# A change to a kernel

A Trainium2 kernel in raw Bass. Each change is traced through the code before it is run; then its result is given, and at the end why.

## The inputs

From the reference program:

~~~python
kernel_name = 'mk_audio_tower_d1_tok_audfeat4096_r4_b67b80'
~~~

The reference program's inputs, by name, type and shape:

~~~text
x: float32 [32, 256, 256]
L0_tok_W_proj: float32 [1024, 1024]
L0_tok_b_proj: float32 [1024]
L0_tok_ln_g: float32 [1024]
L0_tok_ln_b: float32 [1024]
L0_tok_W_wgen: float32 [1024, 40]
L0_tok_b_wgen: float32 [40]
L0_tok_W_ff: float32 [1024, 1024]
L0_tok_b_ff: float32 [1024]
L0_attn_w_qkv: float32 [1536, 1024]
L0_attn_b_qkv: float32 [1536]
L0_attn_w_o: float32 [1024, 512]
L0_attn_b_o: float32 [1024]
L0_ffn_up: float32 [16, 64, 256]
L0_ffn_down: float32 [16, 256, 64]
L0_ffn_perm: int32 [1024]
~~~

## The kernel

This version passes the check below. Parts that the changes do not touch are left out, as marked.

~~~python
import concourse.bass as bass
from concourse import mybir
from contextlib import ExitStack
BATCH, FRAMES, CHANNELS, STRIDE = 32, 256, 256, 4
SEQ = FRAMES // STRIDE
D = CHANNELS * STRIDE
TOKENS = BATCH * SEQ
P = 128
KB = D // P
N = 512
CH = TOKENS // N
TILES = N // P
TAPS, CONV_HEADS = 5, 8
LOGITS = TAPS * CONV_HEADS
PART = 512
HEAD = 64
PAIRS = PART // P
# ... lines 18 to 21 left out
B_PROJ, LN_G, LN_B, B_FF, B_O, B_Q, B_K, B_V, B_GEN = 0, 8, 16, 24, 32, 40, 44, 48, 52
VECS = 53
UNITS = TILES * CONV_HEADS
ROW = P + TAPS - 1
BAND = SEQ * (ROW + 1) + SEQ
def audio_tower(nc, x_t, w_proj, w_ff, w_gen, w_qkv_t, w_o_t, up, down, vecs, perm, *outs):
# ... lines 28 to 34 left out
    band_s = nc.dram_tensor("band_s", [CH, UNITS * BAND], F32, kind="Internal").ap()
    ctx = ExitStack()
    with ctx:
        base = (nc.sbuf_base + 63) // 64 * 64
        def place(name, shape, dt, at):
            return nc.alloc_sbuf_tensor_at(name, shape, dt, offset=base + at)
        def sem(name):
            return ctx.enter_context(nc.semaphore(name))
        KIB = 1024
        R1, R2, CONST = 0, 64 * KIB, 128 * KIB
        STAGE = CONST + 7 * KIB
        LNT = STAGE + 8 * KIB
        E = LNT + 10 * KIB
        ident = place("ident", [P, P], F32, CONST)
        fold = place("fold", [P, LOGITS], F32, CONST + 1792)
        mean_w = place("mean_w", [P, P], F32, CONST + 512)
# ... lines 51 to 65 left out
        stage = place("stage", [P, 4, N], F32, STAGE)
        wg_raw = place("wg_raw", [P, KB, LOGITS], F32, LNT + 6 * KIB)
        wgs = place("wgs", [P, KB, LOGITS], F32, LNT + 8 * KIB)
        c_bc = place("c_bc", [P, LOGITS], F32, CONST + 6688)
        ccol = place("ccol", [P, 1], F32, CONST + 6848)
        diagc = place("diagc", [P, LOGITS], F32, CONST + 6880)
        acc = place("acc", [P, N], F32, LNT)
# ... lines 73 to 78 stand in the diff
        xa_l = place("xa_l", [P, KB, N], F32R, E + 16 * KIB)
        xs = place("xs", [P, KB, N], F32, R2)
        ho = place("ho", [P, KB, N], F32, R2 + 16 * KIB)
        zero = place("zero", [P, UNITS * BAND // P], F32, R2 + 48 * KIB)
        mean_t = place("mean_t", [P, N], F32, E + 52 * KIB)
        db0 = place("db0", [P, KB, N], F32, R2 + 32 * KIB)
# ... lines 85 to 87 left out
        db_late = place("db_late", [P, KB, N], F32, R1)
# ... lines 89 to 93 left out
        ar = place("ar", [P, 2, N // 2], F32, E + 8 * KIB)
# ... lines 95 to 101 left out
        fo = [place(f"fo{i}", [P, N], F32, at)
              for i, at in enumerate((E + 50 * KIB, E + 52 * KIB, LNT + 2 * KIB, LNT + 4 * KIB))]
        sq0 = place("sq0", [P, 2, N], F32, E + 32 * KIB)
        dc = place("dc", [P, KB, N], F32, R1 + 16 * KIB)
# ... lines 106 to 115 stand in the diff
        pr = place("pr", [P, 2, N // 2], F32, E + 40 * KIB)
        pt = place("pt", [P, 2, N // 2], F32, E + 44 * KIB)
# ... lines 118 to 123 stand in the diff
        vs0 = place("vs0", [P, PAIRS, N], F32, LNT)
        h2 = [place(f"h2_{i}", [P, KB, N], F32, E + 32 * i * KIB) for i in range(2)]
        up_f = place("up_f", [P, KB, FF_MID], F32, R1)
        dn_f = place("dn_f", [P, KB * FFB, FF_IN], F32, R1 + 32 * KIB)
        gt = [place(f"gt{i}", [P, FFB, N], F32, at) for i, at in enumerate((R2, R1 + 40 * KIB))]
# ... lines 129 to 131 left out
        dd = place("dd", [P, KB, N], F32, R2 + 48 * KIB)
        mtd = [place(f"mtd{i}", [P, N], F32, at) for i, at in enumerate((E + 48 * KIB, R2 + 8 * KIB))]
        rtd = [place(f"rtd{i}", [P, N], F32, at) for i, at in enumerate((E + 50 * KIB, R2 + 10 * KIB))]
        bank = [ctx.enter_context(nc.psum_tensor(f"bank{i}", [P, N], F32)) for i in range(8)]
# ... lines 136 to 154 stand in the diff
        sm5, exp5, skewed = (sem(s) for s in ("sm5", "exp5", "skewed"))
        band_ld = [[sem(f"band_ld{n}{i}") for i in range(2)] for n in range(2)]
        yt_mm, at_mm, yt_ev, ar_ev = (
            sem(s) for s in ("yt_mm", "at_mm", "yt_ev", "ar_ev"))
        cv_mm, cv_hi, cv_lo, ff_mm, ff_ev, ff_add = (
            sem(s) for s in ("cv_mm", "cv_hi", "cv_lo", "ff_mm", "ff_ev", "ff_add"))
        res_ld = [sem(f"res_ld{i}") for i in range(2)]
        fo_st = [sem(f"fo_st{i}") for i in range(4)]
        c_ld, xc_sc, xc_hi, xc_lo, xc_used = (sem(s) for s in ("c_ld", "xc_sc", "xc_hi", "xc_lo", "xc_used"))
        v_mm, v_ev, qk_mm, q_ev, k_ev = (
            sem(s) for s in ("v_mm", "v_ev", "qk_mm", "q_ev", "k_ev"))
        s_mm, s_masked, s_max, s_sub, s_exp, s_sum, s_rec, s_norm = (
            sem(s) for s in ("s_mm", "s_masked", "s_max", "s_sub", "s_exp", "s_sum", "s_rec", "s_norm"))
        pt_mm, pt_ev, pv_mm, vo_ev, vo_st = (
            sem(s) for s in ("pt_mm", "pt_ev", "pv_mm", "vo_ev", "vo_st"))
        vs_ld, vs_hi, vs_lo, vs_used, o_mm, o_ev = (
            sem(s) for s in ("vs_ld", "vs_hi", "vs_lo", "vs_used", "o_mm", "o_ev"))
        o_ld = [[sem(f"o_ld{i}{g}") for g in range(2)] for i in range(2)]
# ... lines 173 to 193 left out
        def weight_units():
            units = []
            for half in range(2):
                for k in range(KB):
                    cols = slice(half * N, half * N + N)
                    units.append((w_proj[k * P:(k + 1) * P, cols], wp_h[:, k, cols], wp_l[:, k, cols], "v"))
            for half in range(2):
                for k in range(KB):
# ... lines 202 to 216 stand in the diff
        lo_before = [[sum(1 for u in units[:n] if u[3] == who) for n in range(len(units) + 1)] for who in "vg"]
        def one_seq(x, s):
            return x.rearrange("p (t s q) -> p s t q", s=2, q=SEQ)[:, s]
        def cv_out(n, h, s):
            return bank[cv_banks(n, h)[s]][:, 0:N // 2].rearrange("p (t q) -> p t q", q=SEQ)
        def wait_units(e, upto):
            if lo_before[0][upto]:
# ... lines 224 to 246 stand in the diff
        def split3(pe, o, w_hl, x_hl, start, stop):
            (wh, wl), (xh, xl) = w_hl, x_hl
# ... lines 249 to 251 left out
        def ln_sum_pool(g, L, blk):
            g.tensor_tensor(acc[:, :], blk(0), blk(1), ALU.add).then_inc(ln_sum, 1)
            for k in range(2, KB):
                since(g, ln_sum, L, 7, k - 1)
                g.tensor_tensor(acc[:, :], acc[:, :], blk(k), ALU.add).then_inc(ln_sum, 1)
        def ln_mean_pe(pe, L):
            since(pe, ln_sum, L, 7, 7)
            since(pe, ln_std, L - 1, 1, 1)
            pe.matmul(bank[LN_BANK][:, :], mean_w[:, :], acc[:, :], start=True, stop=True).then_inc(ln_mean, 1)
        def ln_center_dve(v, L, k, src, dst):
            if k == 0:
                since(v, ln_mean, L, 1, 1)
            v.tensor_tensor(dst, src, bank[LN_BANK][:, :], ALU.subtract).then_inc(ln_d, 1)
        def ln_square_act(act, L, k, d):
            since(act, ln_d, L, 8, k + 1)
            if k >= 2:
                since(act, ln_vac, L, 7, max(1, k - 2))
            act.activation(squares(L)[:, k % 2, :], d, ACT.Square).then_inc(ln_sq, 1)
        def squares(L):
            return sq0 if isinstance(L, int) and L in (CH - 1, CH) else sq
        def ln_var_add(g, L, k):
            since(g, ln_sq, L, 8, k + 1)
            if k > 1:
                since(g, ln_vac, L, 7, k - 1)
            t, at = (sq8, k) if L >= 3 * CH - 2 else (squares(L), k % 2)
            g.tensor_tensor(vacc[:, :], t[:, 0, :] if k == 1 else vacc[:, :], t[:, at, :],
                            ALU.add).then_inc(ln_vac, 1)
        def ln_var_pool(g, L):
            for k in range(1, KB):
                ln_var_add(g, L, k)
# ... lines 282 to 293 left out
        def stat_sum_pool(g, L, k, blk):
            if k > 1:
                since(g, ln_sum, L, 7, k - 1)
            g.tensor_tensor(acc[:, :], blk(0) if k == 1 else acc[:, :], blk(k), ALU.add).then_inc(ln_sum, 1)
        def stat_copy_act(act, L, S):
# ... lines 299 to 301 left out
            act.activation(mean_t[:, :], bank[LN_BANK][:, :], ACT.Copy).then_inc(st_copied, 1)
        def stat_center(e, L, S, k, src):
# ... lines 304 to 307 left out
            elif L < 3 * CH - 2 and k >= 2:
                since(e, ln_vac, L, 7, max(1, k - 2))
            dst = sq8[:, k, :] if L >= 3 * CH - 2 else sq[:, k % 2, :]
            e.tensor_tensor(dst, src, mean_t[:, :], ALU.subtract).then_inc(ln_d, 1)
        def stat_square_act(act, L, k):
# ... lines 313 to 321 stand in the diff
            for t in range(TILES):
                if L < CH:
                    tokens = vacc[:, t * P:(t + 1) * P]
                else:
                    tokens = vacc[:, :].rearrange("q (p t) -> q t p", t=TILES)[:, t, :]
                mm = pe.matmul(bank[b][:, t:t + 1], tokens, mean_w[:, 0:1],
                               start=True, stop=True)
            mm.then_inc(ln_var, 1)
        def stat_std_act(act, L, b=LN_BANK):
# ... lines 331 to 334 left out
            act.activation(rstd4[:, :], bank[b][:, 0:TILES], ACT.Sqrt, bias=eps[:, 0:1]).then_inc(ln_std, 1)
# ... lines 336 to 340 left out
        def _(sp):
# ... lines 342 to 346 left out
                    sp.dma_start(rows[:, :], perm).then_inc(const_ld, 16)
            for k in range(KB):
# ... lines 349 to 355 stand in the diff
            def a_load(c):
                for k in range(KB):
                    sp.wait_ge(a_lo, (c - 1) * KB + k + 1)
                    sp.dma_start(xs[:, k, :], x_t[k * P:(k + 1) * P, c * N:(c + 1) * N]).then_inc(a_ld[k], 16)
            def stat_store(S, i):
                if i == 0:
                    sp.wait_ge(st_copied, S + 1)
                    sp.dma_start(stat_s[S, 0:1, :], mean_t[0:1, :]).then_inc(mean_st, 16)
                else:
                    sp.wait_ge(ln_rstd, S + 1 if S < CH - 1 else S + CH + 2)
                    if S < CH - 1:
                        sp.dma_start(stat_s[S, 1].rearrange("(t p) -> p t", p=P), rstd4[:, :],
                                     allow_slow_non_contiguous=True).then_inc(rstd_st, 16)
                    else:
                        sp.dma_start(stat_s[S, 1].rearrange("(p t) -> p t", t=TILES), rstd4[:, :]).then_inc(rstd_st, 16)
            def a_store(c, g):
                sp.wait_ge(a_ev, c * KB + 4 * g + 4)
                sp.dma_start(h0_s[c, :, g * 4 * N:(g + 1) * 4 * N],
                             ho[:, 4 * g:4 * g + 4, :]).then_inc(a_st[g], 16)
# ... lines 375 to 381 stand in the diff
                sp.dma_start(db[n][:, :, :], h0_s[n]).then_inc(b_ld[n], 16)
                if n < CH - 1:
                    sp.wait_ge(mean_st, 16 * (n + 1))
                    sp.wait_ge(rstd_st, 16 * (n + 1))
                    if n > 0:
                        sp.wait_ge(y_scaled, KB * n)
                    sp.dma_start(mt[:, :], stat_s[n, 0].partition_broadcast(P)).then_inc(b_ld[n], 16)
# ... lines 389 to 407 stand in the diff
                dst = band0 if n == 0 else band
                for i in range(2):
                    part = slice(i * UNITS // 4, (i + 1) * UNITS // 4)
                    for a in range(2):
                        sp.dma_start(dst[a * SEQ:(a + 1) * SEQ, part, :], src[a][:, part, :])\
                          .then_inc(band_ld[n % 2][i], 16)
            for c in range(CH):
                if c + 1 < CH:
                    a_load(c + 1)
# ... lines 417 to 435 stand in the diff
                if 8 * c + m >= 2:
                    sp.wait_ge(ff_add, 8 * c + m - 1)
# ... lines 438 to 449 left out
            for c in range(CH):
                if c == 1:
                    b_load(2)
                    band_load(2)
                if c == 2:
                    band_skew(3)
# ... lines 456 to 475 stand in the diff
                elif c == 1:
                    sp.wait_ge(qk_mm, 8 * CH)
# ... lines 478 to 481 left out
            def h2_load(c):
                if c == 0:
                    sp.wait_ge(qk_mm, 8 * CH)
                elif c == 1:
                    sp.wait_ge(pv_mm, PAIRS * CH)
                else:
                    sp.wait_ge(ln_d, 8 * (2 * CH + c - 1))
# ... lines 489 to 494 left out
                sp.wait_ge(vo_ev, 8 * c + 2 * m + 2)
                sp.dma_start(vals_s[c, :, m * N:(m + 1) * N], vo[:, :]).then_inc(vo_st, 16)
# ... lines 497 to 503 stand in the diff
                        c_load(c + 2)
# ... lines 505 to 511 stand in the diff
            h2_load(1)
            for i in range(4):
# ... lines 514 to 519 left out
            def d_stat_load(n):
                sp.wait_ge(mean_st, 16 * (CH + n))
                sp.wait_ge(rstd_st, 16 * (CH + n))
# ... lines 523 to 552 left out
        def _(g):
# ... lines 554 to 572 left out
            g.memset(zero[:, :], 0.0).then_inc(zero_ok, 1)
            def a_sum(c, ks):
                for k in ks:
                    since(g, a_ev, c, 8, k + 1)
                    stat_sum_pool(g, c, k, lambda i: ho[:, i, :])
            g.wait_ge(masks_ok, 15)
# ... lines 579 to 584 stand in the diff
            def b_add(c, m):
                since(g, ff_ev, c, 8, m + 1)
                since(g, res_ld[m % 2], c, 64, 16 * (m // 2 + 1))
                g.tensor_tensor(fo[m % 4][:, :], fo[m % 4][:, :], res[:, m % 2, :], ALU.add).then_inc(ff_add, 1)
            def c_sum(n):
                since(g, c_ld, n, 16, 16)
# ... lines 591 to 598 stand in the diff
            for m in range(6):
                b_add(CH - 2, m)
            c_sum(0)
            for m in range(6, KB):
                b_add(CH - 2, m)
# ... lines 604 to 664 left out
        def _(act):
# ... lines 666 to 707 left out
            def y_base(n, k):
                since(act, y_scaled, n, 8, k + 1)
                act.activation(db[n][:, k, :], db[n][:, k, :], ACT.Identity,
                               bias=vec[:, LN_B + k:LN_B + k + 1]).then_inc(y_b, 1)
# ... lines 712 to 748 left out
            for u in range(U_FF, U_FF + 4):
                unit_hi(act, u)
            for h in range(CONV_HEADS + 1):
                if h < CONV_HEADS:
# ... lines 753 to 764 stand in the diff
                    last = lambda e: None
# ... lines 766 to 768 left out
            def xc_high(n, k):
                since(act, xc_sc, n, 8, k + 1)
                released(act, n - 1, k, KB, xc_used, qk_mm)
                act.activation(xc_h[:, k, :], dc[:, k, :], ACT.Copy).then_inc(xc_hi, 1)
# ... lines 773 to 778 stand in the diff
                    act.wait_ge(mean_st, 16 * (CH - 1))
# ... lines 780 to 788 left out
                if not ahead:
                    c_squares(0)
# ... lines 791 to 804 stand in the diff
                    c_std(0)
                    for k in range(KB):
# ... lines 807 to 812 stand in the diff
                    if h == CONV_HEADS:
# ... lines 814 to 819 stand in the diff
            b_step(CH - 1, False)
# ... lines 821 to 829 left out
            def c_pt(c, m, b=PT_BANK):
                since(act, pt_mm, c, PAIRS, m + 1)
                since(act, pv_mm, c, PAIRS, m)
                act.activation(pt[:, :, :], bank[b][:, :].rearrange("p (j n) -> p j n", j=2), ACT.Copy).then_inc(pt_ev, 1)
            def c_vals(c, m, banks=PV_BANK):
                since(act, pv_mm, c, PAIRS, m + 1)
                since(act, vo_st, c, 64, 16 * m)
                for s in range(2):
# ... lines 838 to 844 stand in the diff
                    since(act, v_mm, c, 4, t + 1)
                    since(act, pv_mm, c - 1, PAIRS, PAIRS)
                    act.activation(vv[:, t, :], bank[t][:, :], ACT.Copy).then_inc(v_ev, 1)
            def vs_high(c, ks):
                for k in ks:
                    since(act, vs_ld, c, 16, 16)
                    released(act, c - 1, k, PAIRS, vs_used, o_mm)
# ... lines 852 to 863 stand in the diff
                if ahead and later:
                    c_squares(c + 1)
# ... lines 866 to 872 stand in the diff
                        unit_hi(act, u)
                    vs_high(0, range(PAIRS))
                if ahead:
# ... lines 876 to 930 left out
        def _(v):
# ... lines 932 to 1023 left out
                        a_low(c + 1, k)
            y_prep(0)
# ... lines 1026 to 1032 stand in the diff
                    ins = v.tensor_tensor(one_seq(cv_l[:, h, :], s), cv_out(n, h, s),
                                          one_seq(cv_h[:, h, :].bitcast(F32), s), ALU.subtract)
                ins.then_inc(cv_lo, 1)
            for h in range(CONV_HEADS + 1):
                if h < CONV_HEADS:
# ... lines 1038 to 1056 stand in the diff
                    for k in range(KB):
                        v.tensor_tensor(db_late[:, k, :], db_late[:, k, :], rstd[:, :], ALU.mult).then_inc(xh_sc, 1)
                        if k > 0:
                            y_low(CH - 1, k - 1, db_late)
                    y_low(CH - 1, KB - 1, db_late)
# ... lines 1062 to 1078 left out
            def xc_low(n, k):
                since(v, xc_hi, n, 8, k + 1)
                since(v, xc_sc, n, 8, k + 1)
                v.tensor_tensor(xc_l[:, k, :], dc[:, k, :], xc_h[:, k, :].bitcast(F32),
                                ALU.subtract).then_inc(xc_lo, 1)
# ... lines 1084 to 1125 left out
            def o_low(c, ks):
                for k in ks:
                    since(v, vs_hi, c, 4, k + 1)
                    src = vs0 if c == 0 else vs
                    v.tensor_tensor(vs_l[:, k, :], src[:, k, :], vs_h[:, k, :].bitcast(F32),
                                    ALU.subtract).then_inc(vs_lo, 1)
            def c_step(c, ahead):
                later = not (isinstance(c, int) and c == 0)
# ... lines 1134 to 1143 left out
                else:
                    o_low(0, range(PAIRS))
                c_qk(c, 2)
# ... lines 1147 to 1155 stand in the diff
                    c_qk(c + 1, 0)
            chunks(v, 0, CH - 1, lambda c: c_step(c, True))
            c_step(CH - 1, False)
            def o_evac(c, ms):
                for m in ms:
                    v.wait_ge(o_ld[c % 2][m // 4], 16 * (c // 2 + 1))
                    v.wait_ge(o_mm, 8 * c + m + 1)
                    v.scalar_tensor_tensor(out=h2[c % 2][:, m, :], in0=bank[m][:, :],
                                           scalar=vec[:, B_O + m:B_O + m + 1], in1=h2[c % 2][:, m, :],
                                           op0=ALU.add, op1=ALU.add).then_inc(o_ev, 1)
            def o_sum(c):
                for m in range(SUM_SPLIT, KB):
                    v.wait_ge(o_ev, 8 * c + m + 1)
                    v.wait_ge(ln_sum, 7 * (2 * CH + c) + m - 1)
                    v.tensor_tensor(acc[:, :], acc[:, :], h2[c % 2][:, m, :], ALU.add).then_inc(ln_sum, 1)
# ... lines 1171 to 1222 left out
        def _(pe):
            def a_group(c, g, k):
# ... lines 1225 to 1234 left out
                for m in ms:
                    cols = slice(m * P, (m + 1) * P)
                    mm = split3(pe, bank[m][:, :], (wp_h[:, k, cols], wp_l[:, k, cols]),
# ... lines 1238 to 1242 left out
            def gate_weights():
# ... lines 1244 to 1247 left out
                for k in range(KB):
                    mm = pe.matmul(bank[7][0:LOGITS, 64:65], wg_raw[:, k, :], vec[:, LN_B + k:LN_B + k + 1],
# ... lines 1250 to 1276 left out
            def gate_block(n, k):
                since(pe, yr_lo, n, 8, k + 1)
                if k == 0 and n < CH - 1:
                    pe.wait_ge(a_ev, 8 * (n + 1))
                if k == 0 and n == CH - 1:
                    pe.wait_ge(ff_ev, 8)
                for whole in (True, False) if k == 0 else (False, True):
                    if whole:
                        mm = pe.matmul(bank[7][0:2 * LOGITS, :], wg[:, k, :, :], yr_h[:, k % 2, :],
                                       start=k == 0, stop=k == KB - 1)
                    else:
                        mm = pe.matmul(bank[7][0:LOGITS, :], wg[:, k, 0, :], yr_l[:, k % 2, :],
                                       start=False, stop=False)
                mm.then_inc(yr_used, 1)
            def gate_turn(n):
                since(pe, lg_ev, n, 1, 1)
                for t in range(TILES):
                    mm = pe.matmul(bank[7][:, t * LOGITS:(t + 1) * LOGITS],
# ... lines 1295 to 1305 stand in the diff
                    pe.wait_ge(yt_ev, 8 * n + h - 1)
                y, b = db[n], band0 if n == 0 else band
                for t in range(TILES):
                    mm = pe.transpose(bank[YT_BANKS[h % 2]][:, t * P:(t + 1) * P], y[:, h, t * P:(t + 1) * P],
                                      ident[:, :])
# ... lines 1311 to 1326 stand in the diff
                else:
                    pe.wait_ge(cv_lo, 8 * n + h)
                since(pe, yt_ev, n, 8, h + 1)
                since(pe, ar_ev, n, 8, h + 1)
                halves = [slice(SEQ * i, SEQ * i + SEQ) for i in range(2)]
                for t in range(TILES):
                    for f in range(2):
                        col = t * P + f * SEQ
                        for s in range(2):
                            mm = pe.matmul(bank[cv_banks(n, h)[s]][halves[f], t * SEQ:(t + 1) * SEQ],
                                           yt[halves[s], h % 2, col:col + SEQ],
                                           ar[halves[s], h % 2, t * SEQ:(t + 1) * SEQ], start=True, stop=True)
                mm.then_inc(cv_mm, 1)
            def ff_group(c, g, k):
# ... lines 1341 to 1343 left out
                if isinstance(c, int) and c == 0 and g < 2:
                    wait_units(pe, U_FF + KB * g + k + 1)
                for m in ms:
                    cols = slice(m * P, (m + 1) * P)
                    mm = split3(pe, bank[m][:, :], (wf_h[:, k, cols], wf_l[:, k, cols]),
# ... lines 1349 to 1359 stand in the diff
                    if not ahead and i == 1:
                        pe.wait_ge(ff_ev, 8 * (CH - 1))
                        ln_mean_pe(pe, CH)
                    if not ahead and i == 9:
                        ln_var_pe(pe, CH)
                    ff_group(c, i // KB, i % KB)
                    if c == 1 and 0 <= i - 5 < KB:
                        gate_block(LATE, i - 5)
                    if c == 1 and i == 14:
# ... lines 1369 to 1377 stand in the diff
                    pe.wait_ge(ff_ev, 8 * c)
                else:
# ... lines 1380 to 1388 left out
            turn(0, 0)
            for h in range(CONV_HEADS):
# ... lines 1391 to 1402 stand in the diff
                else:
                    since(pe, q_ev, c, 4, 1)
                    since(pe, k_ev, c, 4, 1)
                for k in range(KB):
                    since(pe, xc_lo, c, 8, k + 1)
                    if isinstance(c, int) and c == 0:
                        wait_units(pe, U_V + k + 1)
                    if beside and k == 4:
                        beside()
                    for t in ts:
                        cols = slice(t * P, (t + 1) * P)
                        mm = split3(pe, bank[t][:, :], (xc_h[:, k, cols], xc_l[:, k, cols]),
                                    (wv_h[:, k, :], wv_l[:, k, :]), k == 0, k == KB - 1)
                        if k == KB - 1:
# ... lines 1417 to 1422 stand in the diff
                    since(pe, q_ev, c - 1, 4, 4)
                    since(pe, k_ev, c - 1, 4, 4)
                cols = slice(m * P, (m + 1) * P)
                for k in range(KB):
                    if m == 0:
                        since(pe, xc_lo, c, 8, k + 1)
                        if first:
                            wait_units(pe, U_QK + 2 * k + 2)
                    for i, (wh, wl) in enumerate(((wq_h, wq_l), (wk_h, wk_l))):
                        mm = split3(pe, bank[i][:, :], (wh[:, k, cols], wl[:, k, cols]),
                                    (xc_h[:, k, :], xc_l[:, k, :]), k == 0, k == KB - 1)
                        if k == KB - 1:
                            mm.then_inc(qk_mm, 1)
                    if m == PAIRS - 1 and k < KB - 1:
                        mm.then_inc(xc_used, 1)
                    if beside and k == 3:
                        beside()
            def c_scores(c, m):
# ... lines 1441 to 1444 left out
                for u in range(TILES // 2):
                    for s in range(2):
                        for i in range(2):
                            at = (2 * u + i) * P + s * SEQ
                            for j in range(2):
                                mm = pe.matmul(bank[4 + j][halves[i], u * P + s * SEQ:u * P + (s + 1) * SEQ],
# ... lines 1451 to 1454 left out
            def c_turn(c, m, b=PT_BANK):
                for j in range(2):
# ... lines 1457 to 1461 left out
                    for u in range(TILES // 2):
                        at = j * N // 2 + u * P
                        mm = pe.transpose(bank[b][:, at:at + P], pr[:, j, u * P:(u + 1) * P], ident[:, :])
                mm.then_inc(pt_mm, 1)
            def c_mix(c, m, banks=PV_BANK):
# ... lines 1467 to 1470 left out
                for t in range(TILES):
                    for j in range(2):
                        col = m * P + j * HEAD
                        for s in range(2):
                            mm = pe.matmul(bank[banks[s]][halves[j], t * SEQ:(t + 1) * SEQ],
# ... lines 1476 to 1478 left out
            def c_step(c, ahead):
                later = not (isinstance(c, int) and c == 0)
# ... lines 1481 to 1547 left out
            def ff_up(c, a, blk):
# ... lines 1549 to 1551 left out
                cols = slice(blk * P, (blk + 1) * P)
                halves = [slice(FF_IN * j, FF_IN * (j + 1)) for j in range(2)]
                for j, r in enumerate(halves):
                    mm = pe.matmul(bank[2 * blk + j][:, :], up_f[r, a, cols], dd[r, a, :], start=True, stop=True)
# ... lines 1556 to 1570 left out
            for s in range(CH * KB):
# ... lines 1572 to 1578 left out
                    if s == VAR_AT[i]:
                        stat_var_pe(pe, 3 * CH - 2 + i, 2 * CH - 3 + i, FF_VAR_BANK)
# ... lines 1581 to 1587 stand in the diff
VAR_BANK = 3
# ... lines 1589 to 1594 stand in the diff
def kernel(**inputs):
    import numpy as np
# ... lines 1597 to 1599 left out
    def cols(v):
# ... lines 1601 to 1617 left out
    for name, v in arrays.items():
        v = np.ascontiguousarray(v)
        given[name] = v
        args.append(nc.dram_tensor(name, v.shape, mybir.dt.from_np(v.dtype), kind="ExternalInput").ap())
    for c in range(CH):
        args.append(nc.dram_tensor(f"out_{c}", (D, N), mybir.dt.float32, kind="ExternalOutput").ap())
# ... lines 1624 to 1627 left out
~~~

## The check

Each version is built for the chip and then run in the instruction-level simulator with its race detector on. The run must end, and the outputs must be finite and agree with the reference within bounds. A version can fail by a data race, a semaphore race, a deadlock, NaN or inf, wrong values, a read of memory that it has not written, or a refusal by the build. The simulator fills memory that was never written with NaN and refuses most reads of bytes that still belong to an earlier tile.

## Change 1, to the kernel above

~~~diff
--- before.py
+++ after.py
@@ -73,6 +73,7 @@
         sq = place("sq", [P, 2, N], F32, LNT + 2 * KIB)
         vacc = place("vacc", [P, N], F32, LNT + 6 * KIB)
         rstd = place("rstd", [P, N], F32, LNT + 8 * KIB)
+        mean3 = place("mean3", [P, N], F32, LNT + 8 * KIB)
         wp_h = place("wp_h", [P, KB, D], F32R, R1)
         wp_l = place("wp_l", [P, KB, D], F32R, R1 + 32 * KIB)
         xa_h = place("xa_h", [P, KB, N], F32R, E)
@@ -106,10 +107,13 @@
         vv = place("vv", [P, TILES, PART], F32, R1)
         wk_h = place("wk_h", [P, KB, PART], F32R, R1 + 32 * KIB)
         wk_l = place("wk_l", [P, KB, PART], F32R, R1 + 48 * KIB)
-        wv_h = place("wv_h", [P, KB, PART], F32R, R2)
-        wv_l = place("wv_l", [P, KB, PART], F32R, R2 + 16 * KIB)
-        wq_h = place("wq_h", [P, KB, PART], F32R, R2 + 32 * KIB)
-        wq_l = place("wq_l", [P, KB, PART], F32R, R2 + 48 * KIB)
+        wk_r = place("wk_r", [P, KB, PART], F32, R1 + 48 * KIB)
+        wv_l = place("wv_l", [P, KB, PART], F32R, R2)
+        wv_r = place("wv_r", [P, KB, PART], F32, R2)
+        wv_h = place("wv_h", [P, KB, PART], F32R, R2 + 16 * KIB)
+        wq_l = place("wq_l", [P, KB, PART], F32R, R2 + 32 * KIB)
+        wq_r = place("wq_r", [P, KB, PART], F32, R2 + 32 * KIB)
+        wq_h = place("wq_h", [P, KB, PART], F32R, R2 + 48 * KIB)
         xc_h = place("xc_h", [P, KB, N], F32R, E)
         xc_l = place("xc_l", [P, KB, N], F32R, E + 16 * KIB)
         qk = place("qk", [P, 2, N], F32, E + 32 * KIB)
@@ -118,6 +122,7 @@
         vo = place("vo", [P, N], F32, E + 52 * KIB)
         wo_h = place("wo_h", [P, PAIRS, D], F32R, R2)
         wo_l = place("wo_l", [P, PAIRS, D], F32R, R2 + 16 * KIB)
+        wo_r = place("wo_r", [P, PAIRS, D], F32, R2 + 16 * KIB)
         vs_h = place("vs_h", [P, PAIRS, N], F32R, R1 + 16 * KIB)
         vs_l = place("vs_l", [P, PAIRS, N], F32R, R1 + 24 * KIB)
         vs = place("vs", [P, PAIRS, N], F32, E + 16 * KIB)
@@ -136,19 +141,20 @@
         LN_BANK = 6
         const_ld = sem("const_ld")
         masks_ok = sem("masks_ok")
-        stage_ld = [sem(f"stage_ld{i}") for i in range(4)]
+        w_ld = [sem(f"w_ld{i}") for i in range(RAW)]
+        ff_used = sem("ff_used")
         w_hi = sem("w_hi")
         w_lo_v = sem("w_lo_v")
         w_lo_g = sem("w_lo_g")
         wg_ok = sem("wg_ok")
         wg_mm, wg_cent, wg_hi, wg_lo = sem("wg_mm"), sem("wg_cent"), sem("wg_hi"), sem("wg_lo")
-        zero_ok, band_zeroed = sem("zero_ok"), [sem(f"band_zeroed{c}") for c in range(CH)]
+        zero_ok, band_zeroed = sem("zero_ok"), sem("band_zeroed")
         a_ld = [sem(f"a_ld{k}") for k in range(KB)]
         a_hi, a_lo, a_used, a_mm, a_ev = (sem(s) for s in ("a_hi", "a_lo", "a_used", "a_mm", "a_ev"))
         a_st = [sem(f"a_st{g}") for g in range(2)]
         ln_sum, ln_vac, ln_mean, ln_d, ln_sq, ln_var, ln_std, ln_rstd = (
             sem(s) for s in ("ln_sum", "ln_vac", "ln_mean", "ln_d", "ln_sq", "ln_var", "ln_std", "ln_rstd"))
-        st_copied, mean_st, rstd_st = sem("st_copied"), sem("mean_st"), sem("rstd_st")
+        st_copied, mean_st, rstd_st, mean3_ok = sem("st_copied"), sem("mean_st"), sem("rstd_st"), sem("mean3_ok")
         b_ld, y_cent = [sem(f"b_ld{n}") for n in range(CH)], sem("y_cent")
         xh_sc, y_scaled, y_b, yr_hi, yr_lo, yr_used, lg_ev, lgt_mm = (
             sem(s) for s in ("xh_sc", "y_scaled", "y_b", "yr_hi", "yr_lo", "yr_used", "lg_ev", "lgt_mm"))
@@ -202,15 +208,18 @@
                     cols = slice(half * N, half * N + N)
                     units.append((w_ff[k * P:(k + 1) * P, cols], wf_h[:, k, cols], wf_l[:, k, cols], "g"))
             for k in range(KB):
-                units.append((w_qkv_t[k * P:(k + 1) * P, 2 * PART:3 * PART], wv_h[:, k, :], wv_l[:, k, :], "v"))
+                units.append((w_qkv_t[k * P:(k + 1) * P, 2 * PART:3 * PART], wv_h[:, k, :], wv_l[:, k, :], "v",
+                              wv_r[:, k, :], k // 2 + 1))
             for k in range(KB):
-                for col, h, l, who in ((0, wq_h, wq_l, "g" if k < 4 else "v"), (1, wk_h, wk_l, "v")):
+                for col, h, l, who, r, dead in ((0, wq_h, wq_l, "g" if k < 4 else "v", wq_r, k // 2 + 1),
+                                                (1, wk_h, wk_l, "v", wk_r, k + 1)):
                     units.append((w_qkv_t[k * P:(k + 1) * P, col * PART:(col + 1) * PART],
-                                  h[:, k, :], l[:, k, :], who))
+                                  h[:, k, :], l[:, k, :], who, r[:, k, :], dead))
             for half in range(2):
                 for k in range(PAIRS):
                     cols = slice(half * N, half * N + N)
-                    units.append((w_o_t[k * P:(k + 1) * P, cols], wo_h[:, k, cols], wo_l[:, k, cols], "g"))
+                    units.append((w_o_t[k * P:(k + 1) * P, cols], wo_h[:, k, cols], wo_l[:, k, cols], "g",
+                                  wo_r[:, k, cols], None))
             return units
         units = weight_units()
         U_PROJ, U_FF, U_V, U_QK, U_O, U_END = 0, 16, 32, 40, 56, 64
@@ -224,23 +233,42 @@
                 e.wait_ge(w_lo_v, lo_before[0][upto])
             if lo_before[1][upto]:
                 e.wait_ge(w_lo_g, lo_before[1][upto])
+        def raw_load(e, u):
+            src, _, _, _, raw, dead = units[u]
+            if dead is None:
+                e.wait_ge(v_mm, 4 * CH)
+            elif dead == KB:
+                e.wait_ge(ff_mm, 8 * CH)
+            else:
+                e.wait_ge(ff_used, dead)
+            if u - RAW >= U_V:
+                who = 0 if units[u - RAW][3] == "v" else 1
+                e.wait_ge((w_lo_v, w_lo_g)[who], lo_before[who][u - RAW + 1])
+            e.dma_start(raw, src).then_inc(w_ld[(u - U_V) % RAW], 16)
+        def unit_landed(e, u):
+            if u >= U_V:
+                i = (u - U_V) % RAW
+                e.wait_ge(w_ld[i], 16 * ((u - U_V) // RAW + 1 + (U_V // 4 if i < 4 else 0)))
+            else:
+                e.wait_ge(w_ld[u % 4], slot_count(u))
         def unit_load(e, u):
             if u >= 4:
                 who = 0 if units[u - 4][3] == "v" else 1
                 e.wait_ge((w_lo_v, w_lo_g)[who], lo_before[who][u - 3])
             src = units[u][0]
-            e.dma_start(stage[:, u % 4, :], src).then_inc(stage_ld[u % 4], 16)
+            e.dma_start(stage[:, u % 4, :], src).then_inc(w_ld[u % 4], 16)
         def slot_count(u):
             return 16 * (u // 4 + 1)
         def unit_views(u):
-            return stage[:, u % 4, :], units[u][1], units[u][2]
+            raw = units[u][4] if u >= U_V else stage[:, u % 4, :]
+            return raw, units[u][1], units[u][2]
         def unit_hi(act, u):
-            act.wait_ge(stage_ld[u % 4], slot_count(u))
+            unit_landed(act, u)
             st, h, _ = unit_views(u)
             act.activation(h, st, ACT.Copy).then_inc(w_hi, 1)
         def unit_lo(e, u):
             e.wait_ge(w_hi, u + 1)
-            e.wait_ge(stage_ld[u % 4], slot_count(u))
+            unit_landed(e, u)
             st, h, l = unit_views(u)
             e.tensor_tensor(l, st, h.bitcast(F32), ALU.subtract)\
              .then_inc(w_lo_v if units[u][3] == "v" else w_lo_g, 1)
@@ -313,9 +341,9 @@
             since(act, ln_d, L, 8, k + 1)
             d = sq8[:, k, :] if L >= 3 * CH - 2 else sq[:, k % 2, :]
             act.activation(d, d, ACT.Square).then_inc(ln_sq, 1)
-        def stat_mean_pe(pe, L):
+        def stat_mean_pe(pe, L, b=LN_BANK):
             since(pe, ln_sum, L, 7, 7)
-            pe.matmul(bank[LN_BANK][:, :], mean_w[:, :], acc[:, :], start=True, stop=True).then_inc(ln_mean, 1)
+            pe.matmul(bank[b][:, :], mean_w[:, :], acc[:, :], start=True, stop=True).then_inc(ln_mean, 1)
         def stat_var_pe(pe, L, S, b=LN_BANK):
             since(pe, ln_vac, L, 7, 7)
             since(pe, st_copied, S, 1, 1)
@@ -349,7 +377,7 @@
                 unit_load(sp, U_PROJ + KB + k)
             def band_zero(c):
                 sp.wait_ge(zero_ok, 1)
-                sp.dma_start(band_s[c].rearrange("(p n) -> p n", p=P), zero[:, :]).then_inc(band_zeroed[c], 16)
+                sp.dma_start(band_s[c].rearrange("(p n) -> p n", p=P), zero[:, :]).then_inc(band_zeroed, 16)
             band_zero(0)
             for u in range(U_FF, U_FF + 4):
                 unit_load(sp, u)
@@ -375,7 +403,7 @@
             def b_load(n):
                 for g in range(2):
                     sp.wait_ge(a_st[g], 16 * (n + 1))
-                if n in (1, 3):
+                if n == 1:
                     sp.wait_ge(a_mm, CH * KB)
                 elif n == 2:
                     sp.wait_ge(yt_mm, KB * n)
@@ -389,19 +417,16 @@
                     sp.dma_start(rt[:, :], stat_s[n, 1].partition_broadcast(P)).then_inc(b_ld[n], 16)
             def band_skew(n):
                 sp.wait_ge(sm5, n * 8 + 8)
-                sp.wait_ge(band_zeroed[n], 16)
+                sp.wait_ge(band_zeroed, 16 * CH)
                 for s in range(2):
                     dst = band_s[n].rearrange("(u n) -> u n", u=UNITS)[:, s * SEQ:s * SEQ + SEQ * (ROW + 1)]
                     dst = dst.rearrange("u (q n) -> q u n", q=SEQ)[:, :, 0:TAPS]
                     sp.dma_start(dst, wk5[s * SEQ:(s + 1) * SEQ, :, :]).then_inc(skewed, 16)
             def band_load(n):
                 sp.wait_ge(skewed, 32 * (n + 1))
-                if n == 0:
-                    for c in range(CH):
-                        sp.wait_ge(band_zeroed[c], 16)
-                elif n == 1:
+                if n == 1:
                     sp.wait_ge(a_mm, CH * KB)
-                else:
+                elif n > 1:
                     sp.wait_ge(at_mm, n * KB)
                 src = band_s[n].rearrange("(u n) -> u n", u=UNITS)[:, TAPS - 1:TAPS - 1 + SEQ * ROW]
                 src = src.rearrange("(m a) (q n) -> a q m n", a=2, q=SEQ)[:, :, :, 0:P]
@@ -417,19 +442,17 @@
                     band_zero(c + 1)
                 if c == CH - 1:
                     b_load(0)
+                    band_load(0)
                 if c > 0:
                     stat_store(c - 1, 0)
                     stat_store(c - 1, 1)
                     band_skew(c - 1)
-                if c == CH - 1:
-                    band_load(0)
                 a_store(c, 0)
                 a_store(c, 1)
             b_load(1)
             band_load(1)
             for u in range(U_FF + 4, U_FF + 12):
                 unit_load(sp, u)
-            b_load(3)
             for u in range(U_FF + 12, U_V):
                 unit_load(sp, u)
             def res_load(c, m):
@@ -456,20 +479,18 @@
                     band_load(3)
                 res_load(c, 0)
                 res_load(c, 1)
-                if c == CH - 1:
-                    for u in range(U_V, U_V + 4):
-                        unit_load(sp, u)
                 for m in range(KB):
+                    if c == CH - 1:
+                        for u in {4: range(U_V, U_QK), 6: range(U_QK, U_QK + 2), 7: range(U_QK + 2, U_QK + 4)}.get(m, ()):
+                            raw_load(sp, u)
                     ff_store(c, m)
                     if m == 5 and c == CH - 2:
                         c_load(0)
                     if m + 2 < KB:
                         res_load(c, m + 2)
-            for u in range(U_V + 4, U_QK + 8):
-                unit_load(sp, u)
+            for u in range(U_QK + 4, U_O):
+                raw_load(sp, u)
             c_load(1)
-            for u in range(U_QK + 8, U_O):
-                unit_load(sp, u)
             def vs_load(c):
                 if c == 0:
                     sp.wait_ge(xc_sc, 8 * CH)
@@ -497,7 +518,7 @@
             for c in range(CH):
                 if c + 1 == CH:
                     for u in range(U_O, U_O + 4):
-                        unit_load(sp, u)
+                        raw_load(sp, u)
                     vs_load(0)
                 for m in range(PAIRS):
                     if m == PAIRS - 1 and c + 2 < CH:
@@ -505,7 +526,7 @@
                     vo_store(c, m)
                     if c + 1 == CH and m == 0:
                         for u in range(U_O + 4, U_END):
-                            unit_load(sp, u)
+                            raw_load(sp, u)
                     if c + 1 == CH and m == 1:
                             h2_load(0)
             vs_load(1)
@@ -579,6 +600,7 @@
             for c in range(CH - 1):
                 a_sum(c, range(1, KB))
                 ln_var_pool(g, c)
+            a_sum(CH - 1, range(1, KB))
             g.wait_ge(at_mm, 8)
             for u in range(U_FF, U_V):
                 unit_lo(g, u)
@@ -591,8 +613,13 @@
                 ln_sum_pool(g, n + CH, lambda k: dc[:, k, :])
             for m in range(3):
                 b_add(0, m)
-            ln_var_pool(g, CH - 1)
-            for m in range(3, KB):
+            for k in range(1, 4):
+                ln_var_add(g, CH - 1, k)
+            for m in range(3, 6):
+                b_add(0, m)
+            for k in range(4, KB):
+                ln_var_add(g, CH - 1, k)
+            for m in range(6, KB):
                 b_add(0, m)
             for m in range(KB):
                 b_add(1, m)
@@ -753,12 +780,16 @@
                     turn_evac(0, h)
                 if h > 0:
                     conv_high(0, h - 1)
+                if h == MEAN_AFTER + 2:
+                    act.wait_ge(ln_mean, CH)
+                    act.activation(mean3[:, :], bank[MEAN_BANK][:, :], ACT.Copy).then_inc(mean3_ok, 1)
             for i in range(2):
                 act.wait_ge(a_st[i], 16 * CH)
             for u in range(U_FF + 4, U_FF + 8):
+                act.wait_ge(ln_d, 8 * (CH - 1) + u - U_FF - 3)
                 unit_hi(act, u)
-            def c_squares(n):
-                for k in range(KB):
+            def c_squares(n, ks=range(KB)):
+                for k in ks:
                     ln_square_act(act, n + CH, k, dc[:, k, :])
             def c_std(n):
                 if isinstance(n, int) and n == 0:
@@ -773,6 +804,7 @@
             def b_step(c, ahead):
                 first = c == 0
                 if first:
+                    act.wait_ge(ln_d, 8 * CH)
                     for k in range(KB):
                         y_base(1, k)
                         unit_hi(act, U_FF + 8 + k)
@@ -791,14 +823,11 @@
                 ff_relu(c, 0)
                 ff_relu(c, 1)
                 ff_relu(c, 2)
-                if first:
-                    for k in range(KB):
-                        ln_square_act(act, CH - 1, k, db_late[:, k, :])
                 if c == 1:
-                    for k in range(4):
-                        y_base(2, k)
+                    y_base(2, 0)
+                    y_base(2, 1)
                     gate_logits(CH - 1)
-                    for k in range(4, KB):
+                    for k in range(2, KB):
                         y_base(2, k)
                     gate_exp(CH - 1)
                 if not ahead:
@@ -807,6 +836,10 @@
                         xc_high(0, k)
                 for m in range(3, 6):
                     ff_relu(c, m)
+                if not ahead:
+                    for k in range(4):
+                        act.wait_ge(ff_used, 4 + k // 2 + 1)
+                        unit_hi(act, U_V + k)
                 for h in range(CONV_HEADS + 1):
                     if ahead and h < CONV_HEADS:
                         turn_evac(c + 1, h)
@@ -814,6 +847,8 @@
                         ff_relu(c, 6)
                     if ahead and h > 0:
                         conv_high(c + 1, h - 1)
+                    if first and h < CONV_HEADS:
+                        ln_square_act(act, CH - 1, h, db_late[:, LATE_ORDER[h], :])
                 ff_relu(c, 7)
             for c in range(CH - 1):
                 b_step(c, True)
@@ -838,7 +873,7 @@
                     act.activation(one_seq(vo[:, :], s),
                                    bank[banks[s]][:, 0:N // 2].rearrange("p (t q) -> p t q", q=SEQ), ACT.Identity,
                                    bias=vec[:, B_V + m:B_V + m + 1]).then_inc(vo_ev, 1)
-            for u in range(U_V, U_V + 16):
+            for u in range(U_V + 4, U_O):
                 unit_hi(act, u)
             def c_values(c, ts):
                 for t in ts:
@@ -852,12 +887,12 @@
                     src = vs0 if c == 0 else vs
                     act.activation(vs_h[:, k, :], src[:, k, :], ACT.Copy).then_inc(vs_hi, 1)
             c_values(0, range(TILES))
-            for u in range(U_V + 16, U_O):
-                unit_hi(act, u)
             c_qk(0, 0)
             def c_step(c, ahead):
                 later = not (isinstance(c, int) and c == 0)
                 c_softmax_exp(c, 0)
+                if ahead and not later:
+                    c_squares(c + 1, range(5))
                 if later:
                     c_vals(c - 1, PAIRS - 1)
                     c_values(c, range(TILES))
@@ -866,7 +901,7 @@
                 c_qk(c, 1)
                 c_pt(c, 0)
                 if ahead and not later:
-                    c_squares(c + 1)
+                    c_squares(c + 1, range(5, KB))
                 c_softmax_exp(c, 1)
                 if not ahead:
                     for u in range(U_O, U_O + 4):
@@ -1026,7 +1061,7 @@
             def band_evac(n, h):
                 since(v, at_mm, n, 8, h + 1)
                 since(v, cv_mm, n, 8, h - 1)
-                v.tensor_copy(ar[:, h % 2, :], bank[AT_BANKS[h % 2]][:, 0:N // 2]).then_inc(ar_ev, 1)
+                v.tensor_copy(ar[:, h % 2, :], bank[AT_BANK][:, 0:N // 2]).then_inc(ar_ev, 1)
             def conv_low(n, h):
                 for s in range(2):
                     v.wait_ge(cv_hi, 16 * n + 2 * h + s + 1)
@@ -1038,19 +1073,13 @@
                     band_evac(0, h)
                 if h > 0:
                     conv_low(0, h - 1)
-            def late_sum():
-                v.wait_ge(b_ld[CH - 1], 16)
-                for k in range(1, KB):
-                    if k > 1:
-                        v.wait_ge(ln_sum, 7 * (CH - 1) + k - 1)
-                    v.tensor_tensor(acc[:, :], db_late[:, 0, :] if k == 1 else acc[:, :], db_late[:, k, :],
-                                    ALU.add).then_inc(ln_sum, 1)
             def b_step(c):
                 if c == 0:
+                    v.wait_ge(mean3_ok, 1)
+                    v.wait_ge(a_mm, 8 * CH)
+                    for k in LATE_ORDER:
+                        v.tensor_tensor(db_late[:, k, :], ho[:, k, :], mean3[:, :], ALU.subtract).then_inc(ln_d, 1)
                     y_prep(1)
-                    late_sum()
-                    for k in range(KB):
-                        ln_center_dve(v, CH - 1, k, db_late[:, k, :], db_late[:, k, :])
                 if c == 1:
                     ln_rstd_dve(v, CH - 1)
                     v.wait_ge(ln_sq, 8 * CH)
@@ -1147,9 +1176,12 @@
                 c_softmax_in(c, 2)
                 c_softmax_out(c, 2)
                 if ahead:
-                    for k in range(KB):
+                    for k in range(LOW_FIRST):
                         xc_low(c + 1, k)
                 c_qk(c, 3)
+                if ahead:
+                    for k in range(LOW_FIRST, KB):
+                        xc_low(c + 1, k)
                 c_softmax_in(c, 3)
                 c_softmax_out(c, 3)
                 if ahead:
@@ -1295,11 +1327,10 @@
                                    lg[:, t * P:(t + 1) * P], fold[0:2 * LOGITS, :], start=True, stop=True)
                 mm.then_inc(lgt_mm, 1)
             def turn(n, h):
-                if h == 0:
-                    pe.wait_ge(y_b, 8 * n + 8)
+                pe.wait_ge(y_b, 8 * n + h + 1)
                 if h < 2:
                     if n == 0:
-                        pe.wait_ge(a_ev, 8 * CH)
+                        pe.wait_ge(a_ev, 8 * (CH - 1) + YT_BANKS[1] + 1)
                     else:
                         pe.wait_ge(ff_ev, 8 * (n - 1) + YT_BANKS[h] + 1)
                 else:
@@ -1311,16 +1342,17 @@
                 mm.then_inc(yt_mm, 1)
                 if h % 4 == 0:
                     pe.wait_ge(band_ld[n % 2][h // 4], 32 * (n // 2 + 1))
-                if h >= 2:
-                    pe.wait_ge(ar_ev, 8 * n + h - 1)
+                if h >= 1:
+                    pe.wait_ge(ar_ev, 8 * n + h)
                 elif n > 0:
-                    pe.wait_ge(ff_ev, 8 * (n - 1) + AT_BANKS[h] + 1)
+                    pe.wait_ge(ff_ev, 8 * (n - 1) + AT_BANK + 1)
                 for u in range(TILES // 2):
-                    mm = pe.transpose(bank[AT_BANKS[h % 2]][:, u * P:(u + 1) * P], b[:, h * TILES // 2 + u, :],
+                    mm = pe.transpose(bank[AT_BANK][:, u * P:(u + 1) * P], b[:, h * TILES // 2 + u, :],
                                       ident[:, :])
                 mm.then_inc(at_mm, 1)
             def conv(n, h):
                 if n == 0:
+                    pe.wait_ge(a_ev, 8 * (CH - 1) + cv_banks(n, h)[1] + 1 + (h == 0))
                     since(pe, cv_lo, n, 8, h - 1)
                 elif h == 0:
                     pe.wait_ge(ff_ev, 8 * (n - 1) + CV_BANKS[0][1] + 1)
@@ -1349,11 +1381,13 @@
                                 (cv_h[:, k, :], cv_l[:, k, :]), k == 0, k == KB - 1)
                     if k == KB - 1:
                         mm.then_inc(ff_mm, 1)
+                if g == 2 and c == CH - 1 and k < KB - 1:
+                    mm.then_inc(ff_used, 1)
             def b_step(c, ahead):
                 LATE = CH - 1
                 for i in range(2 * KB):
-                    if c == 0 and i == 12:
-                        ln_mean_pe(pe, LATE)
+                    if c == 0 and i == KB:
+                        pe.wait_ge(mean3_ok, 1)
                     if c == 1 and i == 1:
                         pe.wait_ge(ff_ev, 8)
                         ln_var_pe(pe, LATE)
@@ -1369,9 +1403,7 @@
                         gate_turn(LATE)
                 if ahead:
                     turn(c + 1, 0)
-                if c == 0:
-                    pe.wait_ge(ln_d, 8 * CH)
-                elif c == 1:
+                if c == 1:
                     pe.wait_ge(ln_std, CH)
                     pe.wait_ge(sm5, 8 * LATE + 1)
                 elif ahead:
@@ -1391,12 +1423,14 @@
                 if h + 1 < CONV_HEADS:
                     turn(0, h + 1)
                 conv(0, h)
+                if h == MEAN_AFTER:
+                    stat_mean_pe(pe, CH - 1, MEAN_BANK)
             for c in range(CH - 1):
                 b_step(c, True)
             b_step(CH - 1, False)
             def c_values(c, ts, beside=None):
-                if isinstance(c, int) and c == 0:
-                    pe.wait_ge(ff_ev, 8 * CH)
+                if c == 0:
+                    pe.wait_ge(ff_ev, 8 * (CH - 1) + TILES)
                 elif 2 in ts:
                     since(pe, pt_ev, c - 1, 4, 4)
                     since(pe, vo_ev, c - 1, 8, 8)
@@ -1417,6 +1451,8 @@
                             mm.then_inc(v_mm, 1)
             def c_qk(c, m, beside=None):
                 first = isinstance(c, int) and c == 0
+                if m == 0 and first:
+                    pe.wait_ge(ff_ev, 8 * CH)
                 if m == 1 or (m == 0 and first):
                     since(pe, v_ev, c, 4, 2)
                 elif m == 0:
@@ -1581,7 +1617,9 @@
                 if s == VAR_AT[0]:
                     stat_mean_pe(pe, 3 * CH - 1)
 A_GROUPS = [(0, 1, 2), (3, 4, 5), (6, 7)]
-YT_BANKS, AT_BANKS, CV_BANKS = (0, 2), (1, 5), ((3, 4), (6, 7))
+YT_BANKS, AT_BANK, CV_BANKS = (0, 2), 1, ((3, 4), (6, 7))
+MEAN_AFTER, MEAN_BANK = 3, 5
+LATE_ORDER = (0, 2, 4, 6, 1, 3, 5, 7)
 PT_BANK, PT_LAST = 2, 6
 PV_BANK, PV_LAST = (7, 3), (7, 0)
 SUM_SPLIT = 5
@@ -1589,6 +1627,8 @@
 CENTERS = ({0: (0, 1), 1: (2, 3), 2: (4, 5), 3: (6, 7)},
            {8: (0, 1), 9: (2, 3), 10: (4, 5), 11: (6, 7)})
 VAR_AT, FF_VAR_BANK = (6, 14), 7
+RAW = 9
+LOW_FIRST = 6
 PREP_AFTER, GATHER_AFTER = 4, 5
 def cv_banks(n, h):
     return CV_BANKS[h % 2 if n == 0 else 0]
~~~

### Trace

1. The hunks in order.
 - `mean3` is added at `LNT + 8 * KIB`, the address of `rstd`.
 - `wv`/`wq` high and low halves swap places, and `wk_r`, `wv_r`, `wq_r`, `wo_r` overlay the low halves.
 - `stage_ld` becomes `w_ld[RAW]`; `ff_used` is new; `band_zeroed` turns from one semaphore per chunk into one; `mean3_ok` is new.
 - The unit tuples gain a raw view and a `dead` mark. `raw_load` and `unit_landed` are new.
 - `stat_mean_pe` takes a bank.
 - On SP, `band_zero` increments the shared semaphore, `b_load` loses chunk 3, `band_skew` waits for `16 * CH`, `band_load(0)` loses its zero waits and moves up, and weight loads move.
 - Pool gains `a_sum(CH - 1)` and splits `ln_var_pool`.
 - Scalar copies `mean3`, splits the squares and moves weight conversions.
 - Vector uses one `AT_BANK`, drops `late_sum` and centers chunk 3 from `ho`.
 - PE gets new waits in `turn`, `conv`, `ff_group`, `c_values`, `c_qk`.
 - Constants: `RAW = 9`, `LOW_FIRST = 6`, `MEAN_BANK = 5`.

2. Sizes first. `TOKENS = 32 * 64 = 2048`, `N = 512`, so `CH = 4`; `KB = 8`; `TILES = 4`; `UNITS = 32`.

3. `w_ld` counts. Units 0 to 31 use `w_ld[u % 4]`, eight loads each, up to 128. From unit 32, `i = (u - 32) % 9`. For u = 32, i = 0, the wait is `16 * (0 + 1 + 8) = 144`, which is eight old loads plus this one. For u = 36, i = 4, the wait is 16. For u = 41, i = 0, it is `16 * (1 + 1 + 8) = 160`. For u = 63, `(63 - 32) // 9 = 3`, i = 4, it is 64, the fourth load on that slot (36, 45, 54, 63). The reuse wait in `raw_load` requires the conversion of unit u − 9. The counts agree with the loads.

4. `ff_used` marks. `if g == 2 and c == CH - 1 and k < KB - 1` gives seven increments, k = 0 to 6. A `wv` unit waits for `k // 2 + 1`, at most 4. A `wk` unit waits for `k + 1`, at most 7, and for k = 7 the mark equals `KB`, which goes to `ff_mm >= 32`. Every value is reachable provided group 2 is reached, whose loop header is in lines left out.

5. The zeroing semaphore. Does every wait on it come after enough issued DMAs? The increment is in `band_zero`: `sp.dma_start(band_s[c]..., zero[:, :]).then_inc(band_zeroed, 16)`, so each call gives 16 and four calls give 64. The new wait, in `band_skew`, is `sp.wait_ge(band_zeroed, 16 * CH)`, that is 64, for every n including 0.

6. Where the calls stand on SP. `band_zero(0)` is called once before the loop. The loop then reads `for c in range(CH):`, `if c + 1 < CH:`, `a_load(c + 1)`, and the next line is `band_zero(c + 1)` at the same indent as `a_load`. Under `if c > 0:` stand `stat_store(c - 1, 0)`, `stat_store(c - 1, 1)` and `band_skew(c - 1)`. By hand:
 - Before: `band_zero(0)`, issued total 16.
 - c = 0: `a_load(1)`, `band_zero(1)`, total 32; no skew; `a_store(0, ...)`.
 - c = 1: `a_load(2)`, `band_zero(2)`, total 48; `stat_store(0, ...)`; then `band_skew(0)` waits for `sm5 >= 8` and for `band_zeroed >= 64`.
 - c = 2 would issue `band_zero(3)`, total 64.

7. Can another queue bring the missing 16? `band_zero` is a closure that always issues on `sp`, and it is defined in the SP block. Its printed calls are `band_zero(0)` and `band_zero(c + 1)`, and only chunk 3 is missing at the wait. The semaphore is new in its scalar form, so an unchanged hidden line that indexed it as a list would not work; no printed line elsewhere increments it. The wait itself is on the issuing sequencer: the Trainium skill's DMA page says DMA engines do not wait on semaphores and that any such wait happens on the sequencer before dispatch. SP therefore stops at `band_skew(0)` and cannot reach `band_zero(3)`, which stands later in the same stream. The value stays at 48.

8. Does the passing code show the contrast? There `band_skew(0)` waited only for `band_zeroed[0]`, which had been issued before the loop, and the wait for all four sat in `band_load(0)` at c = 3, after `band_zero(3)`. The change moved the all-chunk count into the skew, which runs from c = 1. With separate DMAs on one semaphore a count of 16 would not by itself identify chunk 0, which explains the total, but the total is out of reach there.

9. What stops with it. SP behind that wait still owes `a_store(1, ...)`, `a_load(3)` and the later weight loads. Scalar's wait on `a_ld` for chunk 3 can then not be met, and Vector and PE starve behind Scalar. Nothing downstream increments `band_zeroed`, so no schedule releases SP.

10. The remaining places, briefly. Does `mean3` clobber `rstd`? They share bytes; the copy comes at h = 5 of the chunk 0 convolution after `act.wait_ge(ln_mean, CH)`, and Vector reads it behind `mean3_ok`. The next printed `rstd` producer is `ln_rstd_dve(v, CH - 1)` on Vector at c = 1, after the centering; `y_prep(1)` is left out.

11. `MEAN_BANK = 5` is written by PE at h = 3. Is bank 5 otherwise busy? `AT_BANKS` lost 5, and `CV_BANKS` holds 3, 4, 6, 7, so only chunk 3's evacuation and the first feed-forward use it. `conv` at h = 1 waits `a_ev >= 24 + 7 + 1 = 32`, which covers bank 5's evacuation, and `pe.wait_ge(mean3_ok, 1)` at i = 8 precedes group 1, whose banks per `A_GROUPS` are 3, 4, 5 if `ff_group` uses that list. That pairing closes.

12. `AT_BANK` single-buffering: `turn(0, h)` for h ≥ 1 waits `ar_ev >= h`, and `band_evac(0, h - 1)` needs `at_mm >= h`, which the previous turn gave, and `cv_mm` at h − 2, issued earlier on PE. No cycle arises there.

13. `db_late` is written by Vector from `ho` and `mean3`, with `a_mm >= 32` covering the weights in R1. The squares follow `LATE_ORDER`, and `since(act, ln_d, ...)` counts in the same order, so `ln_square_act` at index h reads a written block. Operands are SBUF fp32 and legal.

14. Weighing. The self-blocking wait on SP is met early, in the second trip of the load loop, and holds on every schedule: 48 issued against 64 required, with the fourth zeroing later on the same queue. Other reorderings lie after that point and are not reached. The forecast is a hang, with SP stopped at `sp.wait_ge(band_zeroed, 16 * CH)` for n = 0.

Verdict before the run: it deadlocks (chance of passing: 3 in 100).

### Result

The version deadlocked.

~~~text
DeadlockException: Deadlock detected!
simulate(): machine quiescent with 42 timeline(s) still parked — deadlock:
  core 0 I-1873: parked on SemWait { wait: SyncWait { sync_type: semaphore, id: 135, ant_name: Some("a_st0"), wait_mode: sem_ge_imm, wait_value: Some(32), wait_reg: None }, receive_overhead_ns: 4 }
  core 0 I-244: parked on SemWait { wait: SyncWait { sync_type: semaphore, id: 121, ant_name: Some("band_zeroed"), wait_mode: sem_ge_imm, wait_value: Some(64), wait_reg: None }, receive_overhead_ns: 0 }
  core 0 I-3720: parked on SemWait { wait: SyncWait { sync_type: semaphore, id: 143, ant_name: Some("ln_std"), wait_mode: sem_ge_imm, wait_value: Some(2), wait_reg: None }, receive_overhead_ns: 7 }
  core 0 I-5998: parked on SemWait { wait: SyncWait { sync_type: semaphore, id: 160, ant_name: Some("lg_ev"), wait_mode: sem_ge_imm, wait_value: Some(2), wait_reg: None }, receive_overhead_ns: 29 }
[cut]
~~~

## Trying a fix

Steps 5 to 7 found it: the message's wait on `band_zeroed` for 64 is `band_skew(0)`, reached with 48 issued. A repair must count at most the zeroings issued before each skew, 48 then 64.

~~~diff
--- before.py
+++ after.py
@@ -418,5 +418,5 @@
             def band_skew(n):
                 sp.wait_ge(sm5, n * 8 + 8)
-                sp.wait_ge(band_zeroed, 16 * CH)
+                sp.wait_ge(band_zeroed, 16 * min(n + 3, CH))
                 for s in range(2):
                     dst = band_s[n].rearrange("(u n) -> u n", u=UNITS)[:, s * SEQ:s * SEQ + SEQ * (ROW + 1)]
~~~

The skews now wait for 48, 64, 64 and 64, each the full total issued by then, so SP reaches `band_zero(3)` and no chunk is skewed before its zeroing. `band_load(0)` follows `band_skew(1)`, whose 64 covers the dropped zero waits. The single semaphore stays. The main risk is a second fault in the moved weight loads, in the address shared by `mean3` and `rstd`, or in left-out lines. Chance of passing: 77 in 100.

The patched version passed the check.

The run confirms that the order of waits on SP now closes in the simulator; the patched version was not run on a chip. It cures the fault and keeps the single semaphore. The try's "must" is too strict: one semaphore per chunk, or `band_zero(3)` issued before the first skew, would also remove the blocked wait. Against the version before the change, the patch orders more: `band_skew(0)` also waits for the zeroing of chunks 1 and 2, `band_skew(1)` for that of chunks 2 and 3, and `band_skew(2)` for that of chunk 3. No run tested the weight loads or the `mean3` placement alone.

## Why change 1 failed

A counted wait must be reachable from increments that do not stand behind it, either in the same stream or through the waits of other engines. That follows from the code's order and from the Trainium skill's DMA page, by which the issuing sequencer holds the wait. Before the change one semaphore per chunk protected these lines: `band_skew(n)` asked only for its own zeroing, and the all-chunk wait stood after the last one. A chip would hang as well.

The trace in hindsight. Steps 5 to 7 decided it, and the message confirms the wait and its value.

Step 11 is false in "so only chunk 3's evacuation and the first feed-forward use it": `c_scores` writes `bank[4 + j]`, which for j = 1 is bank 5, and `o_evac` reads `bank[m]`; both come later than the mean. Step 1 is false in listing `ff_group` among the places where PE gets new waits: the diff gives it only an increment, `mm.then_inc(ff_used, 1)`. Step 9's starvation on `a_ld` for chunk 3 is not in the shown part of the message, whose other parked waits are on `a_st0`, `ln_std` and `lg_ev`.

Step 4 leaned on the left-out loop that calls `ff_group` for group 2, step 10 on the left-out `y_prep`, and step 11 guessed that `ff_group` uses `A_GROUPS`. The pass of the patched version, which keeps `mean3`, `MEAN_BANK`, `AT_BANK` and the `w_ld` counts, reports no fault there in the simulator.

To carry over. When per-chunk semaphores are merged into one counted semaphore, compare each wait value, at every trip, with the increments that can arrive without passing that wait. Here they all came from the wait's own queue, so they were the ones issued before it.
